# A change to a kernel

A Trainium2 kernel in raw Bass. Each change is traced through the code before it is run; then its result is given, and at the end why.

## The inputs

From the reference program:

~~~python
kernel_name = 'mk_adj_ffn_d1_adj_r2_e0c368'
~~~

The reference program's inputs, by name, type and shape:

~~~text
x: float32 [128, 64, 128]
adj: float32 [64, 64]
L0_gnn_W1: float32 [256, 128]
L0_gnn_b1: float32 [256]
L0_gnn_g1: float32 [256]
L0_gnn_be1: float32 [256]
L0_gnn_W2: float32 [128, 256]
L0_gnn_b2: float32 [128]
L0_gnn_g2: float32 [128]
L0_gnn_be2: float32 [128]
L0_ffn_router_w: float32 [8, 128]
L0_ffn_w1: float32 [8, 341, 128]
L0_ffn_w2: float32 [8, 128, 341]
L0_ffn_w3: float32 [8, 341, 128]
~~~

## The kernel

This version passes the check below. Parts that the changes do not touch are left out, as marked.

~~~python
import concourse.bass as bass
from concourse import mybir
from contextlib import ExitStack
P = 128
B, N, C = 128, 64, 128
TOK = B * N
T = TOK // P
GT = 4
GR = T // GT
GC = GT * P
QT = T // 4
HID = 256
HALVES = HID // P
E, TOPK, HF = 8, 2, 341
EPS = 1e-5
ACT_TILES = 2
CHUNKS = (20, 32, 12)
RING = 8
UNIT = 2
UNITS = RING // UNIT
SLOTS = tuple(-(-(TOPK * nt + E - 1) // RING) * RING for nt in CHUNKS)
NS = sum(SLOTS)
ROW = C + 1
HA = 342
HB = 2 * HF - HA
PAD = 512 - HA
KC = 114
KJ = (KC, KC, HF - 2 * KC)
def build(nc, x, adj, gw1, gw2, gvec, rw, w13, w2, out):
    f32, f32r, i32 = mybir.dt.float32, mybir.dt.float32r, mybir.dt.int32
    ACT, ALU, AX = mybir.ActivationFunctionType, mybir.AluOpType, mybir.AxisListType.X
    ds = bass.ds
    V, S = nc.vector, nc.scalar
    chunk0 = [sum(CHUNKS[:c]) for c in range(len(CHUNKS))]
    slot0 = [sum(SLOTS[:c]) for c in range(len(CHUNKS))]
    NTX, NSX = max(CHUNKS), max(SLOTS)
    G = [t // GT for t in chunk0] + [GR]
    MID = (G[1] + G[2]) // 2
    PARTS = ((0, G[1]), (G[1], MID), (MID, G[2]), (G[2], GR))
    sent = [nc.dram_tensor(f"sent{c}", [s * P, ROW], f32, kind="Internal").ap() for c, s in enumerate(SLOTS)]
    back = [nc.dram_tensor(f"back{c}", [s * P, C], f32, kind="Internal").ap() for c, s in enumerate(SLOTS)]
    with ExitStack() as ctx:
        def sb(name, shape, dt=f32):
            return ctx.enter_context(nc.sbuf_tensor(name, shape, dt))
        def sem(name):
            return ctx.enter_context(nc.semaphore(name))
        xs = sb("xs", [P, T, C])
        big = sb("big", [P, 2 * TOK + T])
        hid = [big[:, h * TOK:(h + 1) * TOK] for h in range(HALVES)]
        gout = hid[0]
        zrow = big[:, TOK:TOK + T * ROW].rearrange("p (t r) -> p t r", r=ROW)
        w13s = sb("w13s", [P, E * 2 * 2 * HF], f32r)
        w2s = sb("w2s", [KC, E * 3 * 2 * C], f32r)
        zTh, zTl = sb("zTh", [P, 2, P], f32r), sb("zTl", [P, 2, P], f32r)
# ... lines 55 to 57 left out
        def part(n):
            at[0] += n
            return arena[:, at[0] - n:at[0]]
# ... lines 61 to 65 left out
        zslot = part(RING * ROW).rearrange("p (s r) -> p s r", r=ROW)
# ... lines 67 to 69 left out
        ysl = part(RING * C).rearrange("p (s c) -> p s c", c=C)
        zTr = part(2 * GC).rearrange("p (b n) -> p b n", b=2)
        at[0] = lists_at
        tmp = [part(E * NTX) for _ in range(5)]
        pair = [part(TOPK * E * NTX), arena[:, lists_at:lists_at + TOPK * E * NTX]]
        so_e, slot_cmp = tmp[4][0:1, 0:NSX], arena[0:1, lists_at:lists_at + 4 * E * NTX]
        ran = part(E * NTX + 1)
        ident, ones = sb("ident", [P, P]), sb("ones", [P, P])
        blk, ahat = sb("blk", [P, P]), sb("ahat", [P, P])
        gw1s, gw2s = sb("gw1s", [P, HID]), sb("gw2s", [P, HALVES, C])
        vec, rws = sb("vec", [P, 9]), sb("rws", [P, E])
        b1, g1, be1 = vec[:, 0:2], vec[:, 2:4], vec[:, 4:6]
        b2, g2, be2 = vec[:, 6:7], vec[:, 7:8], vec[:, 8:9]
        zero = sb("zero", [P, ROW])
        st6 = sb("st6", [P, T, 6])
        hst = sb("hst", [P, HALVES, GR * 6])
        ost = sb("ost", [P, GR * 6])
        mean, rstd, nmr = sb("mean", [P, T]), sb("rstd", [P, T]), sb("nmr", [P, T])
        rv, rs, rt = sb("rv", [P, T]), sb("rs", [P, T]), sb("rt", [P, T])
        mv = sb("mv", [P, HALVES, 2])
# ... lines 90 to 94 left out
        idx = sb("idx", [P, TOPK, T], i32)
# ... lines 96 to 100 left out
        before = sb("before", [P, P])
        ps = ctx.enter_context(nc.psum_tensor("ps", [P, 8, 512], f32))
# ... lines 103 to 110 left out
        psz = ps[:, 4, 0:P]
        psh = ps[0:KC, 5, 0:3 * P]
        psy = [ps[:, b, 0:2 * C] for b in (6, 7)]
        x_in = [sem(f"x_in{q}") for q in range(4)]
        adj_in, par_in = sem("adj_in"), sem("par_in")
        stage13_in, stage2_in = sem("stage13_in"), sem("stage2_in")
        zeroed = sem("zeroed")
        consts, cleared = sem("consts"), sem("cleared")
        split = sem("split")
        stat_ok = sem("stat_ok")
        dseq = sem("dseq")
        root_in, root_out = sem("root_in"), sem("root_out")
        adj_col, adj_sc, adj_T, adj_ok = sem("adj_col"), sem("adj_sc"), sem("adj_T"), sem("adj_ok")
# ... lines 124 to 132 left out
        v2_ok, sel_ok, rank_mm = sem("v2_ok"), sem("sel_ok"), sem("rank_mm")
        routed, etab_ok = sem("routed"), sem("etab_ok")
        sent_k0, sent_k1 = [sem(f"sent_k0_{h}") for h in range(2)], sem("sent_k1")
        regate = sem("regate")
        slot_in = [sem(f"slot_in{u}") for u in range(UNITS)]
        slot_out = [sem(f"slot_out{u}") for u in range(UNITS)]
        zT_mm, zh_ok, zl_ok = sem("zT_mm"), sem("zh_ok"), sem("zl_ok")
        h13_mm, silu_ok, h_ok = sem("h13_mm"), sem("silu_ok"), sem("h_ok")
        hT_mm, hTh_ok, hTl_ok = sem("hT_mm"), sem("hTh_ok"), sem("hTl_ok")
        y_mm, y_lo, y_ev = sem("y_mm"), sem("y_lo"), sem("y_ev")
        got_k0, got_k1 = [sem(f"got_k0_{h}") for h in range(2)], sem("got_k1")
        stored = sem("stored")
        block = ctx.enter_context(nc.Block())
        @block.sync
        def _(sp):
            xv = x.rearrange("(t p) c -> p t c", p=P)
            def load_x(q):
                sp.dma_start(xs[:, q * QT:(q + 1) * QT, :], xv[:, q * QT:(q + 1) * QT, :]).then_inc(x_in[q], 16)
            sp.dma_start(blk[0:N, 0:N], adj).then_inc(adj_in, 16)
            sp.dma_start(blk[N:P, N:P], adj).then_inc(adj_in, 16)
            load_x(0)
            sp.dma_start(gw1s[:, :], gw1).then_inc(par_in, 16)
            sp.dma_start(vec[:, :], gvec).then_inc(par_in, 16)
            for q in range(1, 4):
                load_x(q)
            sp.dma_start(gw2s[:, :, :], gw2.rearrange("(h p) o -> p h o", p=P)).then_inc(par_in, 16)
            sp.dma_start(rws[:, :], rw).then_inc(par_in, 16)
            with sp.Fori(0, E) as e:
                sp.wait_ge(split, e * 4 + 1)
                sp.dma_start(st13, w13[:, ds(e * (2 * HF), 2 * HF)]).then_inc(stage13_in, 16)
                sp.dma_start(st2[0:KC, :].rearrange("p (j c) -> p j c", j=3)[:, 0:2, :],
                             w2[ds(e * HF, 2 * KC), :].rearrange("(j p) c -> p j c", p=KC)).then_inc(stage2_in, 16)
                sp.dma_start(st2[0:KJ[2], 2 * C:3 * C], w2[ds(e * HF + 2 * KC, KJ[2]), :]).then_inc(stage2_in, 16)
            def step(src, u, src_row, dst, dst_row, done):
                if done is not None:
                    sp.wait_ge(y_ev, done)
                if dst is not None:
                    sp.dma_start(dst[ds(dst_row, UNIT * P), :].rearrange("(s p) c -> p s c", p=P),
                                 ysl[:, UNIT * u:UNIT * u + UNIT, :]).then_inc(slot_out[u], 16)
                if src is not None:
                    sp.dma_start(zslot[:, UNIT * u:UNIT * u + UNIT, :],
                                 src[ds(src_row, UNIT * P), :].rearrange("(s p) c -> p s c", p=P)).then_inc(slot_in[u], 16)
            for c in range(len(CHUNKS)):
                sp.wait_ge(sent_k1, 16 * (chunk0[c] + CHUNKS[c]))
                for u in range(UNITS):
                    n = slot0[c] // UNIT + u
                    step(sent[c], u, u * UNIT * P,
                         back[c - 1] if c else None, (SLOTS[c - 1] - RING + u * UNIT) * P if c else None,
                         UNIT * (n - UNITS + 1) if c else None)
                with sp.Fori(1, SLOTS[c] // RING) as r:
                    for u in range(UNITS):
                        step(sent[c], u, r * (RING * P) + u * UNIT * P,
                             back[c], r * (RING * P) + (u * UNIT - RING) * P,
                             r * RING + (slot0[c] + u * UNIT - RING + UNIT))
            for u in range(UNITS):
                step(None, u, None, back[-1], (SLOTS[-1] - RING + u * UNIT) * P, NS - RING + (u + 1) * UNIT)
            ov = out.rearrange("(t p) c -> p t c", p=P)
            for c, nt in enumerate(CHUNKS):
                sp.wait_ge(got_k1, 16 * (chunk0[c] + nt))
                tiles = slice(chunk0[c], chunk0[c] + nt)
                sp.dma_start(ov[:, tiles, :], xs[:, tiles, :]).then_inc(stored, 16)
            sp.wait_ge(stored, 16 * len(CHUNKS))
        @block.gpsimd
        def _(gp):
            gp.memset(blk[0:N, N:P], 0.0).then_inc(cleared, 1)
            gp.memset(blk[N:P, 0:N], 0.0).then_inc(cleared, 1)
            gp.wait_ge(cleared, 2)
            gp.memset(st2, 0.0).then_inc(split, 1)
            gp.memset(zero[:, :], 0.0).then_inc(consts, 1)
            gp.memset(ident[:, :], 0.0).then_inc(consts, 1)
            gp.memset(ones[:, :], 1.0).then_inc(consts, 1)
            gp.iota(revi[:, :], [[-1, E]], base=E, channel_multiplier=0).then_inc(consts, 1)
            gp.iota(soi, [[1, NSX]], base=0, channel_multiplier=0).then_inc(consts, 1)
            gp.wait_ge(consts, 5)
            gp.affine_select(out=ident[:, :], in_=ident[:, :], compare_op=ALU.not_equal, fill=1.0,
                             base=0, pattern=[[-1, P]], channel_multiplier=1).then_inc(consts, 1)
            gp.affine_select(out=before[:, :], in_=zero[:, 0:P], compare_op=ALU.is_gt, fill=-1.0,
                             base=0, pattern=[[1, P]], channel_multiplier=-1).then_inc(consts, 1)
            gp.tensor_copy(rev[:, :], revi[:, :]).then_inc(consts, 1)
            gp.tensor_copy(so[:, :], soi).then_inc(consts, 1)
            with gp.Fori(0, E) as e:
                gp.wait_ge(stage13_in, e * 16 + 16)
                hi, lo = ds(e * (4 * HF), 2 * HF), ds(e * (4 * HF) + 2 * HF, 2 * HF)
# ... lines 216 to 219 left out
                parts = w2s[:, ds(e * (6 * C), 6 * C)].rearrange("p (j b c) -> p j b c", j=3, b=2)
                raw = st2[0:KC, :].rearrange("p (j c) -> p j c", j=3)
                gp.tensor_copy(parts[:, :, 0, :], raw).then_inc(split, 1)
                gp.wait_ge(split, e * 4 + 4)
                gp.tensor_tensor(parts[:, :, 1, :], raw, parts[:, :, 0, :].bitcast(f32), ALU.subtract).then_inc(split, 1)
            for c, s in enumerate(SLOTS):
                gp.dma_start(sent[c].rearrange("(p s) r -> p s r", p=P),
                             zero[:, :].unsqueeze(1).broadcast_to([P, s, ROW])).then_inc(zeroed, 16)
            gp.wait_ge(zeroed, 16 * len(CHUNKS))
            halves = [((t0, t0 + nt // 2), (t0 + nt // 2, t0 + nt)) for t0, nt in zip(chunk0, CHUNKS)]
            done0, got0 = [0, 0], [0, 0]
            for c, nt in enumerate(CHUNKS):
                gp.wait_ge(routed, c + 1)
                for k in range(TOPK):
                    for h, (a, b) in enumerate(halves[c]):
                        if k:
                            gp.wait_ge(sent_k0[h], 16 * done0[h])
                            gp.tensor_copy(zrow[:, a:b, C], gate2[:, a:b]).then_inc(regate, 1)
                            gp.wait_ge(regate, 2 * c + h + 1)
                        else:
                            done0[h] += b - a
                        for t in range(a, b):
                            gp.indirect_dma_start(sent[c], bass.IndirectOffsetOnAxis(idx[:, k, t:t + 1], 0),
                                                  zrow[:, t, :], None).then_inc(sent_k1 if k else sent_k0[h], 16)
            for c, nt in enumerate(CHUNKS):
                for u in range(UNITS):
                    gp.wait_ge(slot_out[u], 16 * ((slot0[c] + SLOTS[c]) // RING))
                for k in range(TOPK):
                    for h, (a, b) in enumerate(halves[c]):
                        if k:
                            gp.wait_ge(got_k0[h], 16 * got0[h])
                        else:
                            got0[h] += b - a
                        for t in range(a, b):
                            gp.indirect_dma_start(xs[:, t, :], None, back[c],
                                                  bass.IndirectOffsetOnAxis(idx[:, k, t:t + 1], 0),
                                                  compute_op=ALU.add).then_inc(got_k1 if k else got_k0[h], 16)
        @block.scalar
        def _(act):
            roots = [0]
            def root(cols):
                roots[0] += 1
                act.wait_ge(root_in, roots[0])
                S.activation(rs[:, cols], rv[:, cols], ACT.Sqrt).then_inc(root_out, 1)
            root(slice(0, 1))
            def ln_tile(g):
                if g >= 2 * QT // GT:
                    act.wait_ge(agg_mm, g - 2 * QT // GT + 1)
                for t in range((g + 1) * GT - ACT_TILES, (g + 1) * GT):
                    ins = S.activation(fring[:, t % (2 * QT), :], xs[:, t, :], ACT.Identity,
                                       bias=nmr[:, t:t + 1], scale=rstd[:, t:t + 1])
                ins.then_inc(f_act, 1)
            def agg_out(g, b, first=False):
                act.wait_ge(agg_mm, g + 1)
                if not first:
                    act.wait_ge(hid_mm, g * 2 - 2)
                S.activation(aggT[:, b, :], psA[b], ACT.Copy).then_inc(agg_ev, 1)
            def hid_out(g, b):
                for h in range(HALVES):
                    act.wait_ge(hid_mm, g * 2 + (h + 1))
                    S.activation(hid[h][:, ds(g * GC, GC)], psH[b][:, h, :], ACT.Identity,
                                 bias=b1[:, h:h + 1]).then_inc(hid_ev, 1)
            G1 = QT // GT
            root(slice(0, QT))
            act.wait_ge(nmr_ok, 1)
            for g in range(G1):
                ln_tile(g)
            act.wait_ge(par_in, 64)
            for g in range(GR):
                if g == G1 - 1:
                    root(slice(QT, T))
                    act.wait_ge(nmr_ok, 2)
                    ln_tile(g + 1)
                    ln_tile(g + 2)
# ... lines 294 to 300 left out
            root(slice(0, 2))
            act.wait_ge(bn1_ok, 1)
            with act.Fori(0, GR) as g:
                for h in range(HALVES):
                    S.activation(hid[h][:, ds(g * GC, GC)], hid[h][:, ds(g * GC, GC)], ACT.Relu,
                                 bias=bnsh[:, h:h + 1], scale=bnsc[:, h:h + 1]).then_inc(relu_ok, 1)
            root(slice(0, 1))
            act.wait_ge(bn2_ok, 1)
            def bn_apply(c):
                for g in range(chunk0[c] // GT, (chunk0[c] + CHUNKS[c]) // GT):
                    a = gout[:, g * GC:(g + 1) * GC]
                    S.activation(a, a, ACT.Identity, bias=bnsh[:, 2:3], scale=bnsc[:, 2:3]).then_inc(bnout, 1)
            def zr_out(g):
                act.wait_ge(zr_mm, g + 1)
                if g >= 2:
                    act.wait_ge(logit_mm, g - 1)
                S.activation(zTr[:, g % 2, :], psZ[g % 2], ACT.Copy).then_inc(zr_ev, 1)
            def scales(c):
                root(slice(chunk0[c], chunk0[c] + CHUNKS[c]))
            def exps(c):
                act.wait_ge(ex_in, c + 1)
                S.activation(tmp[1][:, 0:E * CHUNKS[c]], tmp[0][:, 0:E * CHUNKS[c]], ACT.Exp).then_inc(ex_out, 1)
                act.wait_ge(v2_ok, c + 1)
                S.activation(sm[:, 3, 0:CHUNKS[c]], sm[:, 2, 0:CHUNKS[c]], ACT.Exp).then_inc(ex_out, 1)
            def scales(p):
                root(slice(PARTS[p][0] * GT, PARTS[p][1] * GT))
            def pair_rows(p, exps_of=None):
                g0, g1 = PARTS[p]
                act.wait_ge(nmr_ok, 2 + p + 1)
                for g in range(g0, g1):
                    for t in range(g * GT, (g + 1) * GT - 1):
# ... lines 332 to 350 left out
            exps(2)
            def z_hi(g, i):
                act.wait_ge(zT_mm, g + 1)
                S.activation(zTh[:, i % 2, :], psz, ACT.Copy).then_inc(zh_ok, 1)
            def silu(g, i):
                act.wait_ge(h13_mm, g + 1)
                S.activation(sil[:, i % 2, :], ps13[i % 2][:, 0:HF], ACT.Silu).then_inc(silu_ok, 1)
            def hT_hi(g, i):
                act.wait_ge(hT_mm, g + 1)
                S.activation(hTh[:, i % 2, :], psh, ACT.Copy).then_inc(hTh_ok, 1)
            def y_low(g, i, used):
                act.wait_ge(y_mm, g + 1)
                if used is not None and i % UNIT == 0:
                    act.wait_ge(slot_out[i // UNIT], used)
                S.activation(ysl[:, i, :], psy[i % 2][:, C:2 * C], ACT.Copy, scale=zslot[:, i, C:ROW]).then_inc(y_lo, 1)
            z_hi(0, 0)
            for g in range(2 * RING):
                z_hi(g + 1, g + 1)
                silu(g, g)
                if g >= 1:
                    hT_hi(g - 1, g - 1)
                if g >= 2:
                    y_low(g - 2, (g - 2) % RING, 16 if g - 2 >= RING else None)
            with act.Fori(2, NS // RING - 1) as r:
                for i in range(RING):
                    g = r * RING + i
                    z_hi(g + 1, i + 1)
                    silu(g, i)
                    hT_hi(g - 1, i - 1)
                    y_low(g - 2, (i - 2) % RING, r * 16 if i >= 2 else r * 16 - 16)
            for i in range(RING + 2):
                g = NS - RING + i
                if i < RING - 1:
                    z_hi(g + 1, i + 1)
                if i < RING:
                    silu(g, i)
                if i < RING + 1:
                    hT_hi(g - 1, i - 1)
                y_low(g - 2, (i - 2) % RING, 16 * ((g - 2) // RING))
        @block.vector
        def _(dve):
            seq, roots, seen = [0], [0], [0]
            def link(ins):
                seq[0] += 1
                ins.then_inc(dseq, 1)
                dve.wait_ge(dseq, seq[0])
            def stats(groups):
                seen[0] += groups
                dve.wait_ge(stat_ok, seen[0])
            def rsqrt(dst, cols):
                roots[0] += 1
                a = rv[:, cols]
                dve.wait_ge(root_out, roots[0])
                link(V.reciprocal(dst, rs[:, cols]))
                link(V.tensor_tensor(rt[:, cols], dst, dst, ALU.mult))
                link(V.tensor_tensor(rt[:, cols], rt[:, cols], a, ALU.mult))
                link(V.tensor_scalar(rt[:, cols], rt[:, cols], -0.5, 1.5, ALU.mult, ALU.add))
                link(V.tensor_tensor(dst, dst, rt[:, cols], ALU.mult))
            dve.wait_ge(consts, 9)
            dve.wait_ge(cleared, 2)
            dve.wait_ge(adj_in, 32)
            link(V.tensor_tensor(blk[:, :], blk[:, :], ident[:, :], ALU.add))
            V.tensor_reduce(deg[:, 0:1], blk[:, :], AX, ALU.add).then_inc(adj_sc, 1)
            link(V.tensor_tensor(ahat[:, :], blk[:, :], ident[:, :], ALU.mult))
            link(V.tensor_reduce(deg[:, 1:2], ahat[:, :], AX, ALU.add))
            link(V.tensor_tensor(deg[:, 2:3], deg[:, 0:1], deg[:, 1:2], ALU.subtract))
            dve.wait_ge(adj_col, 1)
            V.tensor_tensor(rv[:, 0:1], psA[0][:, 0:1], deg[:, 2:3], ALU.add).then_inc(root_in, 1)
            rsqrt(deg[:, 3:4], slice(0, 1))
            V.tensor_scalar(blk[:, :], blk[:, :], deg[:, 3:4], None, ALU.mult).then_inc(adj_sc, 1)
            dve.wait_ge(adj_T, 1)
            V.tensor_scalar(ahat[:, :], psA[1][:, 0:P], deg[:, 3:4], None, ALU.mult).then_inc(adj_ok, 1)
            def ln_stats(t0, n):
                cols = slice(t0, t0 + n)
                s = st6[:, cols, :]
                link(V.tensor_tensor(rs[:, cols], s[:, :, 1], s[:, :, 4], ALU.subtract))
                link(V.tensor_tensor(rt[:, cols], rs[:, cols], rs[:, cols], ALU.mult))
                link(V.tensor_tensor(mean[:, cols], s[:, :, 1], s[:, :, 4], ALU.add))
                link(V.tensor_scalar(mean[:, cols], mean[:, cols], 0.5, None, ALU.mult))
                link(V.tensor_tensor(rv[:, cols], s[:, :, 2], s[:, :, 5], ALU.add))
                link(V.tensor_scalar(rv[:, cols], rv[:, cols], 1.0 / C, EPS, ALU.mult, ALU.add))
                V.scalar_tensor_tensor(rv[:, cols], rt[:, cols], 0.25, rv[:, cols], ALU.mult, ALU.add).then_inc(root_in, 1)
            def ln_scales(t0, n):
                cols = slice(t0, t0 + n)
                ln_stats(t0, n)
                rsqrt(rstd[:, cols], cols)
                V.scalar_tensor_tensor(nmr[:, cols], mean[:, cols], -1.0, rstd[:, cols], ALU.mult, ALU.mult).then_inc(nmr_ok, 1)
            def x_stats(q):
                dve.wait_ge(x_in[q], 16)
                for t in range(q * QT, (q + 1) * QT):
                    ins = V.bn_stats(st6[:, t, :], xs[:, t, :])
                ins.then_inc(stat_ok, 1)
            def ln_group(g):
                if g >= 2 * QT // GT:
                    dve.wait_ge(agg_mm, g - 2 * QT // GT + 1)
                for t in range(g * GT, (g + 1) * GT - ACT_TILES):
                    ins = V.tensor_scalar(fring[:, t % (2 * QT), :], xs[:, t, :],
                                          mean[:, t:t + 1], rstd[:, t:t + 1], ALU.subtract, ALU.mult)
                ins.then_inc(f_ready, 1)
            def hid_stats(g):
                for h in range(HALVES):
                    dve.wait_ge(hid_ev, g * 2 + h + 1)
                    ins = V.bn_stats(hst[:, h, g * 6:(g + 1) * 6], hid[h][:, g * GC:(g + 1) * GC])
                ins.then_inc(stat_ok, 1)
# ... lines 455 to 469 left out
            def bn_finish(n, gamma, beta, at, done):
                V.tensor_scalar(rv[:, 0:n], mv[:, 0:n, 1], EPS, None, ALU.add).then_inc(root_in, 1)
                rsqrt(rstd[:, 0:n], slice(0, n))
                link(V.tensor_tensor(bnsc[:, at:at + n], rstd[:, 0:n], gamma, ALU.mult))
                link(V.tensor_tensor(rt[:, 0:n], mv[:, 0:n, 0], bnsc[:, at:at + n], ALU.mult))
                V.tensor_tensor(bnsh[:, at:at + n], beta, rt[:, 0:n], ALU.subtract).then_inc(done, 1)
# ... lines 476 to 478 left out
            def gout_out(g, b):
                dve.wait_ge(out_mm, g + 1)
                a = gout[:, ds(g * GC, GC)]
                V.tensor_scalar(a, psA[b], b2, None, ALU.add).then_inc(out_ev, 1)
                dve.wait_ge(out_ev, g + 1)
                V.bn_stats(ost[:, ds(g * 6, 6)], a).then_inc(stat_ok, 1)
# ... lines 485 to 490 left out
            def residuals(p):
                g0, g1 = PARTS[p]
                for g in range(g0, g1):
                    dve.wait_ge(outT_mm, g + 1)
                    a = xs[:, g * GT:(g + 1) * GT, :].rearrange("p t c -> p (t c)")
                    V.tensor_tensor(a, psT[g % 3], a, ALU.add).then_inc(x2_ok, 1)
                    if g > g0:
                        row_stats(g - 1)
                row_stats(g1 - 1).then_inc(stat_ok, 1)
                stats(1)
            def row_stats(g):
                dve.wait_ge(x2_ok, g + 1)
                for t in range(g * GT, (g + 1) * GT):
                    ins = V.bn_stats(st6[:, t, :], xs[:, t, :])
                return ins
            def route(c):
# ... lines 507 to 519 left out
                V.tensor_tensor(et(d), lg.rearrange("p t e -> p e t"), over_e(mx), ALU.subtract).then_inc(ex_in, 1)
                dve.wait_ge(ex_in, c + 1)
                link(V.scalar_tensor_tensor(et(key), et(d), 0.0, over_t(rev[:, :]), ALU.is_equal, ALU.mult))
                link(V.tensor_reduce(k1, te(key), AX, ALU.max))
                link(V.tensor_tensor(et(m1), over_t(rev[:, :]), over_e(k1), ALU.is_equal))
                link(V.scalar_tensor_tensor(pf, m1, -1e30, d, ALU.mult, ALU.add))
                V.tensor_reduce(v2, te(pf), AX, ALU.max).then_inc(v2_ok, 1)
                dve.wait_ge(v2_ok, c + 1)
                link(V.tensor_tensor(et(key), et(pf), over_e(v2), ALU.is_equal))
                link(V.tensor_tensor(et(key), et(key), over_t(rev[:, :]), ALU.mult))
                link(V.tensor_reduce(k1, te(key), AX, ALU.max))
                link(V.tensor_tensor(et(m2), over_t(rev[:, :]), over_e(k1), ALU.is_equal))
                V.tensor_tensor(both, m1, m2, ALU.add).then_inc(sel_ok, 1)
                dve.wait_ge(ex_out, 2 * c + 2)
                link(V.tensor_reduce(s, te(ex), AX, ALU.add))
                link(V.scalar_tensor_tensor(den, s, 1e-9, e2, ALU.mult, ALU.add))
# ... lines 536 to 541 left out
                starts = ran[:, 0:n].rearrange("p (e t) -> p e t", t=nt)[:, :, 0]
                dve.wait_ge(rank_mm, c + 1)
                link(V.tensor_tensor_scan(ran[:, 1:n + 1], ones[:, 0:1].broadcast_to([P, n]), tot, 0.0, ALU.mult, ALU.add))
                link(V.tensor_tensor(cn, ends, starts, ALU.subtract))
# ... lines 546 to 552 left out
                with nc.allow_low_precision(reason="places are whole numbers below 2**24"):
# ... lines 554 to 556 left out
                    V.tensor_reduce(idx[:, :, t0:t0 + nt], places.rearrange("p k (e t) -> p k t e", t=nt),
                                    AX, ALU.add).then_inc(routed, 1)
                dve.wait_ge(routed, c + 1)
                cmp = slot_cmp[:, 0:E * ns].rearrange("p (s e) -> p s e", e=E)
                link(V.tensor_tensor(cmp, so[0:1, 0:ns].unsqueeze(2).broadcast_to([1, ns, E]),
                                     cum[0:1, :].unsqueeze(1).broadcast_to([1, ns, E]), ALU.is_ge))
                link(V.tensor_reduce(so_e[:, 0:ns], cmp, AX, ALU.add))
                V.tensor_scalar(etab[0:1, slot0[c]:slot0[c] + ns], so_e[:, 0:ns], float(E - 1), None, ALU.min).then_inc(etab_ok, 1)
            link(V.memset(ran[:, 0:1], 0.0))
            def pair_rows(p):
                g0, g1 = PARTS[p]
                residuals(p)
                ln_scales(g0 * GT, (g1 - g0) * GT)
                for t in range(g0 * GT + GT - 1, g1 * GT, GT):
                    V.tensor_scalar(zrow[:, t, 0:C], xs[:, t, :], mean[:, t:t + 1], rstd[:, t:t + 1],
                                    ALU.subtract, ALU.mult).then_inc(z_dve, 1)
# ... lines 573 to 578 left out
            route(2)
            dve.wait_ge(etab_ok, len(CHUNKS))
            link(V.memset(hsl[:, :, HF:3 * KC], 0.0))
            def z_lo(g, i):
                dve.wait_ge(zh_ok, g + 1)
                V.tensor_tensor(zTl[:, i % 2, :], psz, zTh[:, i % 2, :].bitcast(f32), ALU.subtract).then_inc(zl_ok, 1)
            def gated(g, i):
                dve.wait_ge(silu_ok, g + 1)
                V.tensor_tensor(hsl[:, i % 2, 0:HF], ps13[i % 2][:, HF:2 * HF], sil[:, i % 2, :], ALU.mult).then_inc(h_ok, 1)
            def hT_lo(g, i):
                dve.wait_ge(hTh_ok, g + 1)
                V.tensor_tensor(hTl[:, i % 2, :], psh, hTh[:, i % 2, :].bitcast(f32), ALU.subtract).then_inc(hTl_ok, 1)
            def y_out(g, i):
                dve.wait_ge(y_lo, g + 1)
                V.scalar_tensor_tensor(ysl[:, i, :], psy[i % 2][:, 0:C], zslot[:, i, C:ROW], ysl[:, i, :],
                                       ALU.mult, ALU.add).then_inc(y_ev, 1)
            z_lo(0, 0)
            for g in range(RING):
                z_lo(g + 1, g + 1)
                gated(g, g)
                if g >= 1:
# ... lines 600 to 612 left out
                    z_lo(g + 1, i + 1)
                if i < RING:
                    gated(g, i)
                if i < RING + 1:
                    hT_lo(g - 1, i - 1)
                y_out(g - 2, (i - 2) % RING)
        @block.tensor
        def _(pe):
            mm = nc.tensor.matmul
            dve_sc = [0]
            pe.wait_ge(adj_sc, 1)
            mm(psA[0][:, 0:1], blk[:, :], ones[:, 0:1], start=True, stop=True).then_inc(adj_col, 1)
            pe.wait_ge(adj_sc, 2)
            nc.tensor.transpose(psA[1][:, 0:P], blk[:, :], ident[:, :]).then_inc(adj_T, 1)
            pe.wait_ge(adj_ok, 1)
            pe.wait_ge(par_in, 64)
            def agg(g, b, ring, first=False):
                pe.wait_ge(f_ready, g + 1)
                pe.wait_ge(f_act, g + 1)
                if not first:
                    pe.wait_ge(agg_ev, g - 1)
                for u in range(GT):
                    ins = mm(psA[b][:, u * P:(u + 1) * P], fring[:, ring + u, :], ahat[:, :], start=True, stop=True)
                ins.then_inc(agg_mm, 1)
            def hidden(g, b, first=False):
                pe.wait_ge(agg_ev, g + 1)
                if not first:
                    pe.wait_ge(hid_ev, g * 2 - 2)
                for h in range(HALVES):
                    mm(psH[b][:, h, :], gw1s[:, h * P:(h + 1) * P], aggT[:, b, :], start=True, stop=True).then_inc(hid_mm, 1)
            agg(0, 0, 0, True)
            for g in range(GR):
# ... lines 645 to 647 left out
            def graph_out(g, b):
                pe.wait_ge(out_ev, g - 1)
                for h in range(HALVES):
                    pe.wait_ge(relu_ok, g * 2 + (h + 1))
                    ins = mm(psA[b], gw2s[:, h, :], hid[h][:, ds(g * GC, GC)], start=(h == 0), stop=(h == HALVES - 1))
                ins.then_inc(out_mm, 1)
# ... lines 654 to 658 left out
            with pe.Fori(1, GR // 2) as j:
                graph_out(j * 2, 0)
                graph_out(j * 2 + 1, 1)
            def back_to_rows(*groups):
                for g in range(*groups):
                    pe.wait_ge(bnout, g + 1)
                    if g >= 3:
                        pe.wait_ge(x2_ok, g - 2)
                    for u in range(GT):
                        ins = nc.tensor.transpose(psT[g % 3][:, u * P:(u + 1) * P],
                                                  gout[:, g * GC + u * P:g * GC + (u + 1) * P], ident[:, :])
                    ins.then_inc(outT_mm, 1)
            def z_cols(g, b, first=False):
                pe.wait_ge(z_ok, g + 1)
                pe.wait_ge(z_dve, g + 1)
                if not first:
                    pe.wait_ge(zr_ev, g - 1)
                for u in range(GT):
                    ins = nc.tensor.transpose(psZ[b][:, u * P:(u + 1) * P], zrow[:, g * GT + u, 0:C], ident[:, :])
                ins.then_inc(zr_mm, 1)
            def logits(g, b, c):
                pe.wait_ge(zr_ev, g + 1)
                for u in range(GT):
                    ins = mm(psL[c % 2][:, ds((g * GT + (u - chunk0[c])) * E, E)], zTr[:, b, u * P:(u + 1) * P],
                             rws[:, :], start=True, stop=True)
                ins.then_inc(logit_mm, 1)
            def ranks(c):
                n = E * CHUNKS[c]
                pe.wait_ge(sel_ok, c + 1)
                if c:
                    pe.wait_ge(routed, c)
                mm(psR[:, 0:n], before[:, :], tmp[3][:, 0:n], start=True, stop=True)
                mm(psR[:, n:2 * n], ones[:, :], tmp[3][:, 0:n], start=True, stop=True).then_inc(rank_mm, 1)
            def columns(p, c, rows=None, ranks_of=None):
                g0, g1 = PARTS[p]
# ... lines 694 to 714 left out
            def zT(g, i, turn, first=False):
                if not first:
                    pe.wait_ge(zl_ok, g)
                if i % UNIT == 0:
                    pe.wait_ge(slot_in[i // UNIT], turn)
                nc.tensor.transpose(psz, zslot[:, i, 0:C], ident[:, :]).then_inc(zT_mm, 1)
            def w13_at(e, part, c0, n):
                return w13s[:, ds(e * (4 * HF) + (part * 2 * HF + c0), n)]
            def w2_at(e, j, k):
                return w2s[0:k, ds(e * (6 * C) + j * 2 * C, 2 * C)]
            def h13(g, i, e):
                b = i % 2
                cols = ((ps13[b][:, 0:HA], 0, HA), (ps13[b][:, HA:2 * HF], HA, HB))
                for z, part, st, sp_ in ((zTh, 0, True, False), (zTh, 1, False, False), (zTl, 0, False, True)):
                    for o, c0, n in cols:
                        ins = mm(o, z[:, b, :], w13_at(e, part, c0, n), start=st, stop=sp_)
                ins.then_inc(h13_mm, 1)
            def hT(g, i, first=False):
                pe.wait_ge(h_ok, g + 1)
                if not first:
                    pe.wait_ge(hTl_ok, g)
                for j in range(3):
                    ins = nc.tensor.transpose(psh[:, j * P:(j + 1) * P], hsl[:, i % 2, j * KC:(j + 1) * KC], ident[:, :])
                ins.then_inc(hT_mm, 1)
            def y(g, i, e, first=False):
                if not first:
                    pe.wait_ge(y_ev, g - 1)
                for j, k in enumerate(KJ):
                    for h in (hTh, hTl):
                        ins = mm(psy[i % 2], h[0:k, i % 2, j * P:(j + 1) * P], w2_at(e, j, k),
                                 start=(j == 0 and h is hTh), stop=(j == 2 and h is hTl))
                ins.then_inc(y_mm, 1)
            def experts(g, n):
                return nc.values_load_multi_w_load_instructions(
                    etab[0:1, ds(g, n)], engines=(mybir.EngineType.PE,), min_val=0, max_val=E - 1,
                    skip_runtime_bounds_check_because="the table is clamped to E - 1 and counts from 0")[1]
            def addresses(e, e2):
                if e is not None:
                    for part in range(2):
                        for c0, n in ((0, HA), (HA, HB)):
                            pe.lower_ap(w13_at(e, part, c0, n))
                if e2 is not None:
                    for j, k in enumerate(KJ):
                        pe.lower_ap(w2_at(e2, j, k))
# ... lines 759 to 768 left out
            HR = RING // 2
# ... lines 770 to 800 left out
def kernel(x, adj, L0_gnn_W1, L0_gnn_b1, L0_gnn_g1, L0_gnn_be1, L0_gnn_W2, L0_gnn_b2, L0_gnn_g2, L0_gnn_be2,
# ... lines 802 to 822 left out
    args = [nc.dram_tensor(k, v.shape, mybir.dt.from_np(v.dtype), kind="ExternalInput").ap() for k, v in arrays.items()]
    out = nc.dram_tensor("out_rows", (TOK, C), mybir.dt.float32, kind="ExternalOutput").ap()
# ... lines 825 to 828 left out
~~~

## The check

Each version is built for the chip and then run in the instruction-level simulator with its race detector on. The run must end, and the outputs must be finite and agree with the reference within bounds. A version can fail by a data race, a semaphore race, a deadlock, NaN or inf, wrong values, a read of memory that it has not written, or a refusal by the build. The simulator fills memory that was never written with NaN and refuses most reads of bytes that still belong to an earlier tile.

## Change 1, to the kernel above

~~~diff
--- before.py
+++ after.py
@@ -20,7 +20,7 @@
 UNITS = RING // UNIT
 SLOTS = tuple(-(-(TOPK * nt + E - 1) // RING) * RING for nt in CHUNKS)
 NS = sum(SLOTS)
-ROW = C + 1
+ROW = C + 2
 HA = 342
 HB = 2 * HF - HA
 PAD = 512 - HA
@@ -38,14 +38,16 @@
     MID = (G[1] + G[2]) // 2
     PARTS = ((0, G[1]), (G[1], MID), (MID, G[2]), (G[2], GR))
     sent = [nc.dram_tensor(f"sent{c}", [s * P, ROW], f32, kind="Internal").ap() for c, s in enumerate(SLOTS)]
-    back = [nc.dram_tensor(f"back{c}", [s * P, C], f32, kind="Internal").ap() for c, s in enumerate(SLOTS)]
+    back = nc.dram_tensor("back", [SLOTS[0] * P, C], f32, kind="Internal").ap()
+    home = [None] + [nc.dram_tensor(f"home{c}", [(TOPK * CHUNKS[c] + 1) * P, C], f32, kind="Internal").ap()
+                     for c in range(1, len(CHUNKS))]
     with ExitStack() as ctx:
         def sb(name, shape, dt=f32):
             return ctx.enter_context(nc.sbuf_tensor(name, shape, dt))
         def sem(name):
             return ctx.enter_context(nc.semaphore(name))
         xs = sb("xs", [P, T, C])
-        big = sb("big", [P, 2 * TOK + T])
+        big = sb("big", [P, 2 * TOK + 2 * T])
         hid = [big[:, h * TOK:(h + 1) * TOK] for h in range(HALVES)]
         gout = hid[0]
         zrow = big[:, TOK:TOK + T * ROW].rearrange("p (t r) -> p t r", r=ROW)
@@ -74,13 +76,16 @@
         pair = [part(TOPK * E * NTX), arena[:, lists_at:lists_at + TOPK * E * NTX]]
         so_e, slot_cmp = tmp[4][0:1, 0:NSX], arena[0:1, lists_at:lists_at + 4 * E * NTX]
         ran = part(E * NTX + 1)
+        def home_of(g):
+            return big[:, (g - G[1]) * GT * TOPK * C:(g - G[1] + 1) * GT * TOPK * C].rearrange(
+                "p (t k c) -> p t k c", k=TOPK, c=C)
         ident, ones = sb("ident", [P, P]), sb("ones", [P, P])
         blk, ahat = sb("blk", [P, P]), sb("ahat", [P, P])
         gw1s, gw2s = sb("gw1s", [P, HID]), sb("gw2s", [P, HALVES, C])
         vec, rws = sb("vec", [P, 9]), sb("rws", [P, E])
         b1, g1, be1 = vec[:, 0:2], vec[:, 2:4], vec[:, 4:6]
         b2, g2, be2 = vec[:, 6:7], vec[:, 7:8], vec[:, 8:9]
-        zero = sb("zero", [P, ROW])
+        blank = sb("blank", [P, ROW])
         st6 = sb("st6", [P, T, 6])
         hst = sb("hst", [P, HALVES, GR * 6])
         ost = sb("ost", [P, GR * 6])
@@ -114,7 +119,7 @@
         x_in = [sem(f"x_in{q}") for q in range(4)]
         adj_in, par_in = sem("adj_in"), sem("par_in")
         stage13_in, stage2_in = sem("stage13_in"), sem("stage2_in")
-        zeroed = sem("zeroed")
+        zeroed, blanked = sem("zeroed"), sem("blanked")
         consts, cleared = sem("consts"), sem("cleared")
         split = sem("split")
         stat_ok = sem("stat_ok")
@@ -136,11 +141,14 @@
         regate = sem("regate")
         slot_in = [sem(f"slot_in{u}") for u in range(UNITS)]
         slot_out = [sem(f"slot_out{u}") for u in range(UNITS)]
+        slot_home = [sem(f"slot_home{u}") for u in range(UNITS)]
         zT_mm, zh_ok, zl_ok = sem("zT_mm"), sem("zh_ok"), sem("zl_ok")
         h13_mm, silu_ok, h_ok = sem("h13_mm"), sem("silu_ok"), sem("h_ok")
         hT_mm, hTh_ok, hTl_ok = sem("hT_mm"), sem("hTh_ok"), sem("hTl_ok")
         y_mm, y_lo, y_ev = sem("y_mm"), sem("y_lo"), sem("y_ev")
         got_k0, got_k1 = [sem(f"got_k0_{h}") for h in range(2)], sem("got_k1")
+        dest_ok, home_in = sem("dest_ok"), sem("home_in")
+        summed, added, last_in = sem("summed"), sem("added"), sem("last_in")
         stored = sem("stored")
         block = ctx.enter_context(nc.Block())
         @block.sync
@@ -163,42 +171,65 @@
                 sp.dma_start(st2[0:KC, :].rearrange("p (j c) -> p j c", j=3)[:, 0:2, :],
                              w2[ds(e * HF, 2 * KC), :].rearrange("(j p) c -> p j c", p=KC)).then_inc(stage2_in, 16)
                 sp.dma_start(st2[0:KJ[2], 2 * C:3 * C], w2[ds(e * HF + 2 * KC, KJ[2]), :]).then_inc(stage2_in, 16)
-            def step(src, u, src_row, dst, dst_row, done):
-                if done is not None:
-                    sp.wait_ge(y_ev, done)
-                if dst is not None:
-                    sp.dma_start(dst[ds(dst_row, UNIT * P), :].rearrange("(s p) c -> p s c", p=P),
-                                 ysl[:, UNIT * u:UNIT * u + UNIT, :]).then_inc(slot_out[u], 16)
-                if src is not None:
-                    sp.dma_start(zslot[:, UNIT * u:UNIT * u + UNIT, :],
-                                 src[ds(src_row, UNIT * P), :].rearrange("(s p) c -> p s c", p=P)).then_inc(slot_in[u], 16)
-            for c in range(len(CHUNKS)):
+            def load(c, u, row):
+                sp.dma_start(zslot[:, UNIT * u:UNIT * u + UNIT, :],
+                             sent[c][ds(row, UNIT * P), :].rearrange("(s p) r -> p s r", p=P)).then_inc(slot_in[u], 16)
+            def store_back(u, row, done):
+                sp.wait_ge(y_ev, done)
+                sp.dma_start(back[ds(row, UNIT * P), :].rearrange("(s p) c -> p s c", p=P),
+                             ysl[:, UNIT * u:UNIT * u + UNIT, :]).then_inc(slot_out[u], 16)
+            def rows_sent(c):
                 sp.wait_ge(sent_k1, 16 * (chunk0[c] + CHUNKS[c]))
+            RP = RING * P
+            rows_sent(0)
+            for u in range(UNITS):
+                load(0, u, u * UNIT * P)
+            with sp.Fori(1, SLOTS[0] // RING) as r:
                 for u in range(UNITS):
-                    n = slot0[c] // UNIT + u
-                    step(sent[c], u, u * UNIT * P,
-                         back[c - 1] if c else None, (SLOTS[c - 1] - RING + u * UNIT) * P if c else None,
-                         UNIT * (n - UNITS + 1) if c else None)
-                with sp.Fori(1, SLOTS[c] // RING) as r:
-                    for u in range(UNITS):
-                        step(sent[c], u, r * (RING * P) + u * UNIT * P,
-                             back[c], r * (RING * P) + (u * UNIT - RING) * P,
-                             r * RING + (slot0[c] + u * UNIT - RING + UNIT))
+                    store_back(u, r * RP + (u * UNIT - RING) * P, r * RING + (u * UNIT + UNIT - RING))
+                    load(0, u, r * RP + u * UNIT * P)
+            rows_sent(1)
             for u in range(UNITS):
-                step(None, u, None, back[-1], (SLOTS[-1] - RING + u * UNIT) * P, NS - RING + (u + 1) * UNIT)
+                store_back(u, (SLOTS[0] - RING + u * UNIT) * P, SLOTS[0] - RING + u * UNIT + UNIT)
+                load(1, u, u * UNIT * P)
+            with sp.Fori(1, SLOTS[1] // RING) as r:
+                for u in range(UNITS):
+                    sp.wait_ge(slot_home[u], r * 32)
+                    load(1, u, r * RP + u * UNIT * P)
+            rows_sent(2)
             ov = out.rearrange("(t p) c -> p t c", p=P)
-            for c, nt in enumerate(CHUNKS):
-                sp.wait_ge(got_k1, 16 * (chunk0[c] + nt))
-                tiles = slice(chunk0[c], chunk0[c] + nt)
-                sp.dma_start(ov[:, tiles, :], xs[:, tiles, :]).then_inc(stored, 16)
-            sp.wait_ge(stored, 16 * len(CHUNKS))
+            def store(g, groups=1):
+                sp.dma_start(ov[:, g * GT:(g + groups) * GT, :], xs[:, g * GT:(g + groups) * GT, :]).then_inc(stored, 16)
+            def load_home(g, c, done):
+                rows = home[c][(g - G[c]) * GT * TOPK * P:(g + 1 - G[c]) * GT * TOPK * P, :]
+                sp.dma_start(home_of(g), rows.rearrange("(t p k) c -> p t k c", p=P, k=TOPK)).then_inc(done, 16)
+            for r in range(SLOTS[2] // RING):
+                for u in range(UNITS):
+                    sp.wait_ge(slot_home[u], 32 * (SLOTS[1] // RING + r))
+                    load(2, u, r * RP + u * UNIT * P)
+                    n = r * UNITS + u - UNITS
+                    if 0 <= n < G[2] - G[1]:
+                        load_home(G[1] + n, 1, home_in)
+            sp.wait_ge(got_k1, 16 * CHUNKS[0])
+            store(0, G[1])
+            for g in range(G[1], G[2]):
+                sp.wait_ge(added, g - G[1] + 1)
+                store(g)
+            for u in range(UNITS):
+                sp.wait_ge(slot_home[u], 32 * ((NS - SLOTS[0]) // RING))
+            for g in range(G[2], GR):
+                load_home(g, 2, last_in)
+            for g in range(G[2], GR):
+                sp.wait_ge(added, g - G[1] + 1)
+                store(g)
+            sp.wait_ge(stored, 16 * (1 + GR - G[1]))
         @block.gpsimd
         def _(gp):
             gp.memset(blk[0:N, N:P], 0.0).then_inc(cleared, 1)
             gp.memset(blk[N:P, 0:N], 0.0).then_inc(cleared, 1)
             gp.wait_ge(cleared, 2)
             gp.memset(st2, 0.0).then_inc(split, 1)
-            gp.memset(zero[:, :], 0.0).then_inc(consts, 1)
+            gp.memset(blank[:, :], 0.0).then_inc(consts, 1)
             gp.memset(ident[:, :], 0.0).then_inc(consts, 1)
             gp.memset(ones[:, :], 1.0).then_inc(consts, 1)
             gp.iota(revi[:, :], [[-1, E]], base=E, channel_multiplier=0).then_inc(consts, 1)
@@ -206,7 +237,7 @@
             gp.wait_ge(consts, 5)
             gp.affine_select(out=ident[:, :], in_=ident[:, :], compare_op=ALU.not_equal, fill=1.0,
                              base=0, pattern=[[-1, P]], channel_multiplier=1).then_inc(consts, 1)
-            gp.affine_select(out=before[:, :], in_=zero[:, 0:P], compare_op=ALU.is_gt, fill=-1.0,
+            gp.affine_select(out=before[:, :], in_=blank[:, 0:P], compare_op=ALU.is_gt, fill=-1.0,
                              base=0, pattern=[[1, P]], channel_multiplier=-1).then_inc(consts, 1)
             gp.tensor_copy(rev[:, :], revi[:, :]).then_inc(consts, 1)
             gp.tensor_copy(so[:, :], soi).then_inc(consts, 1)
@@ -223,8 +254,12 @@
                 gp.wait_ge(split, e * 4 + 4)
                 gp.tensor_tensor(parts[:, :, 1, :], raw, parts[:, :, 0, :].bitcast(f32), ALU.subtract).then_inc(split, 1)
             for c, s in enumerate(SLOTS):
-                gp.dma_start(sent[c].rearrange("(p s) r -> p s r", p=P),
-                             zero[:, :].unsqueeze(1).broadcast_to([P, s, ROW])).then_inc(zeroed, 16)
+                gp.wait_ge(zeroed, 16 * c)
+                gp.iota(blank[:, C + 1:ROW].bitcast(i32), [[0, 1]], base=TOPK * CHUNKS[c] * P,
+                        channel_multiplier=1).then_inc(blanked, 1)
+                gp.wait_ge(blanked, c + 1)
+                gp.dma_start(sent[c].rearrange("(s p) r -> p s r", p=P),
+                             blank[:, :].unsqueeze(1).broadcast_to([P, s, ROW])).then_inc(zeroed, 16)
             gp.wait_ge(zeroed, 16 * len(CHUNKS))
             halves = [((t0, t0 + nt // 2), (t0 + nt // 2, t0 + nt)) for t0, nt in zip(chunk0, CHUNKS)]
             done0, got0 = [0, 0], [0, 0]
@@ -235,25 +270,44 @@
                         if k:
                             gp.wait_ge(sent_k0[h], 16 * done0[h])
                             gp.tensor_copy(zrow[:, a:b, C], gate2[:, a:b]).then_inc(regate, 1)
-                            gp.wait_ge(regate, 2 * c + h + 1)
                         else:
                             done0[h] += b - a
+                        gp.iota(zrow[:, a:b, C + 1].bitcast(i32), [[TOPK * P, b - a]],
+                                base=(a - chunk0[c]) * TOPK * P + k, channel_multiplier=TOPK).then_inc(dest_ok, 1)
+                        if k:
+                            gp.wait_ge(regate, 2 * c + h + 1)
+                        gp.wait_ge(dest_ok, 4 * c + 2 * k + h + 1)
                         for t in range(a, b):
                             gp.indirect_dma_start(sent[c], bass.IndirectOffsetOnAxis(idx[:, k, t:t + 1], 0),
                                                   zrow[:, t, :], None).then_inc(sent_k1 if k else sent_k0[h], 16)
-            for c, nt in enumerate(CHUNKS):
-                for u in range(UNITS):
-                    gp.wait_ge(slot_out[u], 16 * ((slot0[c] + SLOTS[c]) // RING))
-                for k in range(TOPK):
-                    for h, (a, b) in enumerate(halves[c]):
-                        if k:
-                            gp.wait_ge(got_k0[h], 16 * got0[h])
-                        else:
-                            got0[h] += b - a
-                        for t in range(a, b):
-                            gp.indirect_dma_start(xs[:, t, :], None, back[c],
-                                                  bass.IndirectOffsetOnAxis(idx[:, k, t:t + 1], 0),
-                                                  compute_op=ALU.add).then_inc(got_k1 if k else got_k0[h], 16)
+            gathers = [(k, h, t) for k in range(TOPK) for h, (a, b) in enumerate(halves[0]) for t in range(a, b)]
+            def scatter(i, c, y_count):
+                gp.wait_ge(y_ev, y_count)
+                gp.indirect_dma_start(home[c], bass.IndirectOffsetOnAxis(zslot[:, i, C + 1:ROW].bitcast(i32), 0),
+                                      ysl[:, i, :], None).then_inc(slot_home[i // UNIT], 16)
+            for n in range(SLOTS[1]):
+                if n == RING:
+                    for u in range(UNITS):
+                        gp.wait_ge(slot_out[u], 16 * (SLOTS[0] // RING))
+                scatter(n % RING, 1, slot0[1] + n + 1)
+                if RING <= n < RING + len(gathers):
+                    k, h, t = gathers[n - RING]
+                    if k and t == halves[0][h][0]:
+                        gp.wait_ge(got_k0[h], 16 * (halves[0][h][1] - halves[0][h][0]))
+                    gp.indirect_dma_start(xs[:, t, :], None, back, bass.IndirectOffsetOnAxis(idx[:, k, t:t + 1], 0),
+                                          compute_op=ALU.add).then_inc(got_k1 if k else got_k0[h], 16)
+            for n in range(SLOTS[2]):
+                scatter(n % RING, 2, slot0[2] + n + 1)
+                if n >= RING and n - RING < 2 * (G[2] - G[1]):
+                    g, step = G[1] + (n - RING) // 2, (n - RING) % 2
+                    y = home_of(g)
+                    if step == 0:
+                        gp.wait_ge(home_in, 16 * (g - G[1] + 1))
+                        gp.tensor_tensor(y[:, :, 0, :], y[:, :, 0, :], y[:, :, 1, :], ALU.add).then_inc(summed, 1)
+                    else:
+                        gp.wait_ge(summed, g - G[1] + 1)
+                        a = xs[:, g * GT:(g + 1) * GT, :]
+                        gp.tensor_tensor(a, a, y[:, :, 0, :], ALU.add).then_inc(added, 1)
         @block.scalar
         def _(act):
             roots = [0]
@@ -358,26 +412,33 @@
             def hT_hi(g, i):
                 act.wait_ge(hT_mm, g + 1)
                 S.activation(hTh[:, i % 2, :], psh, ACT.Copy).then_inc(hTh_ok, 1)
-            def y_low(g, i, used):
+            R0 = SLOTS[0] // RING
+            def y_low(g, i, turn, by_pool=False):
                 act.wait_ge(y_mm, g + 1)
-                if used is not None and i % UNIT == 0:
-                    act.wait_ge(slot_out[i // UNIT], used)
-                S.activation(ysl[:, i, :], psy[i % 2][:, C:2 * C], ACT.Copy, scale=zslot[:, i, C:ROW]).then_inc(y_lo, 1)
-            z_hi(0, 0)
-            for g in range(2 * RING):
-                z_hi(g + 1, g + 1)
-                silu(g, g)
-                if g >= 1:
-                    hT_hi(g - 1, g - 1)
-                if g >= 2:
-                    y_low(g - 2, (g - 2) % RING, 16 if g - 2 >= RING else None)
-            with act.Fori(2, NS // RING - 1) as r:
+                if i % UNIT == 0 and by_pool:
+                    act.wait_ge(slot_home[i // UNIT], turn * 32 - R0 * 32)
+                elif i % UNIT == 0 and not (isinstance(turn, int) and turn == 0):
+                    act.wait_ge(slot_out[i // UNIT], turn * 16)
+                S.activation(ysl[:, i, :], psy[i % 2][:, C:2 * C], ACT.Copy, scale=zslot[:, i, C:C + 1]).then_inc(y_lo, 1)
+            def turn(r, old=False, new=False):
                 for i in range(RING):
                     g = r * RING + i
                     z_hi(g + 1, i + 1)
                     silu(g, i)
-                    hT_hi(g - 1, i - 1)
-                    y_low(g - 2, (i - 2) % RING, r * 16 if i >= 2 else r * 16 - 16)
+                    if i or not (isinstance(r, int) and r == 0):
+                        hT_hi(g - 1, i - 1)
+                    if i >= 2:
+                        y_low(g - 2, i - 2, r, new)
+                    elif not (isinstance(r, int) and r == 0):
+                        y_low(g - 2, i + RING - 2, r - 1, old)
+            z_hi(0, 0)
+            turn(0)
+            turn(1)
+            with act.Fori(2, R0 + 1) as r:
+                turn(r)
+            turn(R0 + 1, old=False, new=True)
+            with act.Fori(R0 + 2, NS // RING - 1) as r:
+                turn(r, old=True, new=True)
             for i in range(RING + 2):
                 g = NS - RING + i
                 if i < RING - 1:
@@ -386,7 +447,7 @@
                     silu(g, i)
                 if i < RING + 1:
                     hT_hi(g - 1, i - 1)
-                y_low(g - 2, (i - 2) % RING, 16 * ((g - 2) // RING))
+                y_low(g - 2, (i - 2) % RING, (g - 2) // RING, True)
         @block.vector
         def _(dve):
             seq, roots, seen = [0], [0], [0]
@@ -590,7 +651,7 @@
                 V.tensor_tensor(hTl[:, i % 2, :], psh, hTh[:, i % 2, :].bitcast(f32), ALU.subtract).then_inc(hTl_ok, 1)
             def y_out(g, i):
                 dve.wait_ge(y_lo, g + 1)
-                V.scalar_tensor_tensor(ysl[:, i, :], psy[i % 2][:, 0:C], zslot[:, i, C:ROW], ysl[:, i, :],
+                V.scalar_tensor_tensor(ysl[:, i, :], psy[i % 2][:, 0:C], zslot[:, i, C:C + 1], ysl[:, i, :],
                                        ALU.mult, ALU.add).then_inc(y_ev, 1)
             z_lo(0, 0)
             for g in range(RING):
@@ -616,6 +677,13 @@
                 if i < RING + 1:
                     hT_lo(g - 1, i - 1)
                 y_out(g - 2, (i - 2) % RING)
+            dve.wait_ge(added, G[2] - G[1])
+            for g in range(G[2], GR):
+                y = home_of(g)
+                dve.wait_ge(last_in, 16 * (g - G[2] + 1))
+                link(V.tensor_tensor(y[:, :, 0, :], y[:, :, 0, :], y[:, :, 1, :], ALU.add))
+                a = xs[:, g * GT:(g + 1) * GT, :]
+                V.tensor_tensor(a, a, y[:, :, 0, :], ALU.add).then_inc(added, 1)
         @block.tensor
         def _(pe):
             mm = nc.tensor.matmul
~~~

### Trace

1. The hunks in order.
- `ROW` goes from 129 to 130. This touches `zrow`, `zslot`, `blank` and `sent`.
- `back` becomes one tensor for chunk 0. `home[1]` and `home[2]` are new, with `(2*nt+1)*128` rows. `big` grows by 64 floats.
- `home_of(g)` views `big`. `zero` is renamed `blank`.
- New semaphores: `blanked`, `slot_home`, `dest_ok`, `home_in`, `summed`, `added`, `last_in`.
- The SP loops are rewritten. Chunk 0 still goes through `back`; chunks 1 and 2 are only loaded, and `home` is read back in groups.
- Pool gains an iota into `blank` and `zrow`, scatters into `home`, interleaved gathers, and sums.
- ACT gets new waits in `y_low`; scale becomes `C:C+1` there and on DVE.
- DVE gains a tail for groups 13 to 15.

2. Constants. `SLOTS` = (48, 72, 32), `NS` = 152, `slot0` = 0, 48, 120, turns 6+9+4 = 19. `G` = [0, 5, 13, 16]. `zrow` ends at 8192 + 64*130 = 16512, and `big` has 16384 + 128 = 16512. That fits exactly. The other growth is small (`zslot` 32 bytes, `blank` 4). The arena's size line is left out.

3. Do the destination numbers match the read-back? `zrow[:, a:b, C + 1]` receives `(t-chunk0)*256 + 2p + k`. `load_home` reads `"(t p k) c -> p t k c"`, so row t*256 + 2p + k. They agree. Blank rows receive 256*nt + p, at most 256*nt + 127, inside `(2*nt+1)*128` rows. The fill is now `"(s p) r -> p s r"`, so slot row (s, p) carries partition p's spare row, and one scatter never names a row twice. All 256*nt real rows are written once, so nothing unwritten is read back.

4. Does the iota overwrite a row still being sent? For k=1 the iota follows `gp.wait_ge(sent_k0[h], 16 * done0[h])`. For k=0 it follows `routed`, and those tiles are fresh. `dest_ok` gets one increment per (c, k, h), and the wait 4c+2k+h+1 gives 1, 2, 3, 4, then 5. The `blank` iota follows `gp.wait_ge(zeroed, 16 * c)`, so the preceding fill has ended, and `blanked` precedes the next. Closed.

5. SP, chunk 0. Turn r=1, u=0: `done` = 8-6 = 2, the first two slots. Turn 5, u=3: 40+6+2-8 = 40. The tail gives 42 to 48. Each `load` follows the `y_ev` of the slots it overwrites. In chunk 1, r=1 waits `slot_home[u]` at 32: two scatters of 16, which also read the index in `zslot`. At r=8 it is 256. Chunk 2, r=0 waits 288, all nine turns of that unit. So every chunk 1 scatter has ended before r=1 issues `load_home(5)`.

6. ACT reuse of `ysl`. The loop `Fori(2, R0 + 1)` runs r = 2 to 6; at r=6 the wait is `slot_out` 96, six stores. Turn 7, i≥2, waits `slot_home` at 32; i<2 belongs to turn 6 and waits `slot_out[3]` at 96. Turns 8 to 17 use Pool counts for both. In the tail, g-2 = 142 is turn 17, unit 3: 17*32 - 192 = 352 = 11 turns, 6 to 16. For turn 0 the guard skips the wait. All counts are exact.

7. Can it hang? Pool scatter n=8 first waits `slot_out` at 96, which needs `y_ev` 48 and `rows_sent(1)`, whose sends Pool issued earlier. SP's load of chunk 1 turn 1 needs scatters 0 to 7, issued before that. Pool's first sum is at n=8 of chunk 2 and needs `home_in` 16; SP issues that load at r=1, u=0 after scatters 0 and 1 of chunk 2. The last sum group, g=12, is loaded at r=2, u=3 after scatters 14 and 15, and Pool needs it at n=22. The sums end at n=23, below 32. SP's final waits are 32*13 = 416, and 9+4 = 13 turns. No cycle.

8. `gathers` has 40 entries, at n = 8 to 47, inside 72. Each k=1 half waits `got_k0[h]` at 160, ten gathers. `got_k1` reaches 320 = 16*20. The accumulates to one tile are ordered.

9. What else lives under `home_of`? Groups 5 to 12 cover floats 0 to 8191, formerly `gout`; 13 to 15 reach 11263, over `zrow` tiles. SP passed `rows_sent(2)`, that is `sent_k1` 1024, and Pool awaited the k=0 sends before those k=1 sends. `gout` was transposed before the residuals and routing that lead to `routed`. Closed.

10. Engines and `added`. The Pool sums are SBUF to SBUF, [128, 4, 128], legal. The second waits `summed`. Pool raises `added` to 8, DVE waits 8 before adding its three, and SP waits 9 to 11 after that: the two incrementers do not mix. `stored` totals 1 + 11 stores.

11. `home_in` and `last_in` are awaited in steps of 16 while later loads may be in flight. The Trainium skill's DMA page warns that early engine completions of a later DMA can fill such a count. Does this make a race here? All increments come from one SP queue. The printed passing code looks alike on Pool's queue: `sent_k1` is awaited at 320 by SP while chunk 1's sends may already increment it; but there Pool waits for chunk 1's own k=0 sends before it issues those k=1 sends. That is not proof for the SP queue. The concern stays open.

12. Spare rows. Empty slots write `home[c][256*nt + p]`. At the end of chunk 1 several slots may be wholly blank, and nothing orders scatter n against n+1; only n+8 is ordered, by step 6. So two DMAs may write the same DRAM rows. The DMA page says DMAs through one engine are not ordered. The values are all zero (gate 0) and those rows are never read, so no output depends on it. Whether the detector follows the indexed rows of Pool's own queue is not shown. This also stays open.

13. Values. `C:C+1` keeps the gate as scale. The integer column moves as bits through 4-byte copies and PE reads only `0:C`. Chunk 0 adds through accumulates; the others add k=0 and k=1 and then the residual. Other uses of `zero` or `back` could stand in unseen lines; no guess is made.

14. Weighing. Counts, turns and addresses close, so hang, NaN and wrong values are unlikely. The riskiest accesses are the overlapping spare-row scatters, possible as a DRAM race, then the stepwise `home_in` and `last_in` waits. The riskiest access that closes is the load over `zrow`, by `rows_sent(2)`. The forecast is a pass, with a data race as the main alternative.

Verdict before the run: it passes the check (chance of passing: 60 in 100).

### Result

The version failed with a data race.

~~~text
RaceCondition: Single-core race (core 0)
WRITE(home1) without proper synchronization with prior op WRITE(home1) that updates slot_home1 to 288, but this WRITE only waited on slot_home1 >= 256. Both are SDMA packets (numbered per (queue, engine) ring, over the whole run, in the order their producers registered them): prior is packet #238 on SWDGE queue 0 (qPoolDynamic) engine 0; current is packet #239 on SWDGE queue 0 (qPoolDynamic) engine 0: same ring (engine 0), but no packet from #238 up to (not including) #239 carries DMB or WB, and a bit on the later packet itself orders nothing before it. Remedy: DMB or WB on the earlier packet  [cut]
Prior Instruction I-1212 :  PL DMACopy out=[dt.float32@home1_set:[[128, 8320], [1, 128]]] in=[dt.float32@arena_set+2790:[[6186, 128], [1, 128]], dt.int32@arena_set+519:[[6186, 128], [1, 1]], R[Pool_last_index_1210]] queue=qPoolDynamic mode=Copy oob_is_err=True cce_op=AluOpType.bypass single_packet=False ant_dge_precooked=False  update:S[slot_home1]+=16
Current Instruction I-1216 :  PL DMACopy out=[dt.float32@home1_set:[[128, 8320], [1, 128]]] in=[dt.float32@arena_set+2918:[[6186, 128], [1, 128]], dt.int32@arena_set+649:[[6186, 128], [1, 1]], R[Pool_last_index_1214]] queue=qPoolDynamic mode=Copy oob_is_err=True cce_op=AluOpType.bypass single_packet=False ant_dge_precooked=False  update:S[slot_home2]+=16
~~~

## Trying a fix

Step 12 left this open. Offsets 519 and 649 differ by `ROW`, so the writers are slots 3 and 4; count 288 makes them n = 67 and 68. Spare rows must differ within a ring of eight. Step 11's stepwise `home_in` and `last_in` waits need semaphores per group too.

~~~diff
--- before.py
+++ after.py
@@ -40,5 +40,5 @@
     sent = [nc.dram_tensor(f"sent{c}", [s * P, ROW], f32, kind="Internal").ap() for c, s in enumerate(SLOTS)]
     back = nc.dram_tensor("back", [SLOTS[0] * P, C], f32, kind="Internal").ap()
-    home = [None] + [nc.dram_tensor(f"home{c}", [(TOPK * CHUNKS[c] + 1) * P, C], f32, kind="Internal").ap()
+    home = [None] + [nc.dram_tensor(f"home{c}", [(TOPK * CHUNKS[c] + RING) * P, C], f32, kind="Internal").ap()
                      for c in range(1, len(CHUNKS))]
     with ExitStack() as ctx:
@@ -148,6 +148,6 @@
         y_mm, y_lo, y_ev = sem("y_mm"), sem("y_lo"), sem("y_ev")
         got_k0, got_k1 = [sem(f"got_k0_{h}") for h in range(2)], sem("got_k1")
-        dest_ok, home_in = sem("dest_ok"), sem("home_in")
-        summed, added, last_in = sem("summed"), sem("added"), sem("last_in")
+        dest_ok, home_in = sem("dest_ok"), [sem(f"home_in{n}") for n in range(GR - G[1])]
+        summed, added = sem("summed"), sem("added")
         stored = sem("stored")
         block = ctx.enter_context(nc.Block())
@@ -201,7 +201,7 @@
             def store(g, groups=1):
                 sp.dma_start(ov[:, g * GT:(g + groups) * GT, :], xs[:, g * GT:(g + groups) * GT, :]).then_inc(stored, 16)
-            def load_home(g, c, done):
+            def load_home(g, c):
                 rows = home[c][(g - G[c]) * GT * TOPK * P:(g + 1 - G[c]) * GT * TOPK * P, :]
-                sp.dma_start(home_of(g), rows.rearrange("(t p k) c -> p t k c", p=P, k=TOPK)).then_inc(done, 16)
+                sp.dma_start(home_of(g), rows.rearrange("(t p k) c -> p t k c", p=P, k=TOPK)).then_inc(home_in[g - G[1]], 16)
             for r in range(SLOTS[2] // RING):
                 for u in range(UNITS):
@@ -210,5 +210,5 @@
                     n = r * UNITS + u - UNITS
                     if 0 <= n < G[2] - G[1]:
-                        load_home(G[1] + n, 1, home_in)
+                        load_home(G[1] + n, 1)
             sp.wait_ge(got_k1, 16 * CHUNKS[0])
             store(0, G[1])
@@ -219,5 +219,5 @@
                 sp.wait_ge(slot_home[u], 32 * ((NS - SLOTS[0]) // RING))
             for g in range(G[2], GR):
-                load_home(g, 2, last_in)
+                load_home(g, 2)
             for g in range(G[2], GR):
                 sp.wait_ge(added, g - G[1] + 1)
@@ -255,11 +255,13 @@
                 gp.tensor_tensor(parts[:, :, 1, :], raw, parts[:, :, 0, :].bitcast(f32), ALU.subtract).then_inc(split, 1)
             for c, s in enumerate(SLOTS):
-                gp.wait_ge(zeroed, 16 * c)
-                gp.iota(blank[:, C + 1:ROW].bitcast(i32), [[0, 1]], base=TOPK * CHUNKS[c] * P,
-                        channel_multiplier=1).then_inc(blanked, 1)
-                gp.wait_ge(blanked, c + 1)
-                gp.dma_start(sent[c].rearrange("(s p) r -> p s r", p=P),
-                             blank[:, :].unsqueeze(1).broadcast_to([P, s, ROW])).then_inc(zeroed, 16)
-            gp.wait_ge(zeroed, 16 * len(CHUNKS))
+                fills = sent[c].rearrange("(q i p) r -> i p q r", i=RING, p=P)
+                for i in range(RING):
+                    gp.wait_ge(zeroed, 16 * (c * RING + i))
+                    gp.iota(blank[:, C + 1:ROW].bitcast(i32), [[0, 1]], base=(TOPK * CHUNKS[c] + i) * P,
+                            channel_multiplier=1).then_inc(blanked, 1)
+                    gp.wait_ge(blanked, c * RING + i + 1)
+                    gp.dma_start(fills[i, :, :, :],
+                                 blank[:, :].unsqueeze(1).broadcast_to([P, s // RING, ROW])).then_inc(zeroed, 16)
+            gp.wait_ge(zeroed, 16 * RING * len(CHUNKS))
             halves = [((t0, t0 + nt // 2), (t0 + nt // 2, t0 + nt)) for t0, nt in zip(chunk0, CHUNKS)]
             done0, got0 = [0, 0], [0, 0]
@@ -303,5 +305,5 @@
                     y = home_of(g)
                     if step == 0:
-                        gp.wait_ge(home_in, 16 * (g - G[1] + 1))
+                        gp.wait_ge(home_in[g - G[1]], 16)
                         gp.tensor_tensor(y[:, :, 0, :], y[:, :, 0, :], y[:, :, 1, :], ALU.add).then_inc(summed, 1)
                     else:
@@ -681,5 +683,5 @@
             for g in range(G[2], GR):
                 y = home_of(g)
-                dve.wait_ge(last_in, 16 * (g - G[2] + 1))
+                dve.wait_ge(home_in[g - G[1]], 16)
                 link(V.tensor_tensor(y[:, :, 0, :], y[:, :, 0, :], y[:, :, 1, :], ALU.add))
                 a = xs[:, g * GT:(g + 1) * GT, :]
~~~

Each ring position now has its own 128 spare rows, so two scatters can share one only eight slots apart, where ACT's `slot_home` wait orders them through `y_ev`. The highest index is (2*nt+8)*128 - 1, inside `home`. The 24 fills wait for one another; `zeroed` ends at 384. Each group's load has its own semaphore. New risks are nine more semaphores, the four-way view of `sent`, and faults later than the first one found. A pass is likelier than not. Chance of passing: 75 in 100.

The patched version passed the check.

The pass confirms that the `home1` write race is gone. It does not show that the per-group `home_in` was needed, since no run tested that hunk alone, and the patched version was not run on a chip. The patch cures the fault and keeps the scatters free of each other; 24 serial fills replace three. "only eight slots apart" is inexact: slots 16 or more apart, in multiples of eight, also share rows, equally ordered.

## Why change 1 failed

The rule that decides is the message's: on one ring without DMB or WB, a later packet's write is not ordered after an earlier packet's write, and the Trainium skill's DMA page says the same of DMAs through one engine. Before the change no two of these stores shared a row: SP stored each pair of slots to its own rows of `back`.

On a chip this race is real but harmless: the gate of empty rows is 0, and `load_home` reads only rows 0 to 8191 of `home[1]`. Only the checker objects.

The trace in hindsight. Step 12 reached the fault and did not carry it through. It left open whether the detector follows indexed rows, and step 14 ranked a pass above it. Harmless values do not order two writes.

The printed code was enough to see the risk: 72*128 - 64*128 = 1024 empty rows share 128 spare rows, and several neighbouring scatters may be in flight. If each expert's rows are packed into whole slots, as `etab` suggests, at most 64 + 7 = 71 slots hold a real row, so at least one slot is wholly empty. The lines that compute the places are left out.

For the spare rows, step 3 checked uniqueness within one scatter only. Step 12's "only n+8 is ordered" is too narrow: in chunk 1, n+5 to n+7 are ordered too, because DVE runs `z_lo` for slot n+3 before `y_out` for slot n, and SP loads slot n+3 only after its `slot_home` wait.

Step 11's concern about `last_in` was sound. The next load that raises `last_in` is ordered neither after the wait nor after the increments that the wait counts, and packets on different engines are unordered, so a chip could be harmed. The failing run reported only the `home1` race, so it does not tell whether the check objects to these waits. The patched version gives each group its own semaphore, awaited at 16.

To carry over. When scatters send padding rows to shared spare rows, check uniqueness across all the scatters that can be in flight together, not only within one. Equal or unread values do not remove the race that the check reports.
